# A change to a kernel

A Trainium2 kernel in raw Bass. Each change is traced through the code before it is run; then its result is given, and at the end why.

## The inputs

The reference program's inputs, by name, type and shape:

~~~text
x: float32 [8, 100, 128]
ctx_1024: float32 [8, 1444, 128]
fside_BxSxS2_0: float32 [8, 100, 1444]
fside_Bx16xSxS2_0: float32 [8, 16, 100, 1444]
fside_SxS2_0: float32 [100, 1444]
mask_BxS2_bk0: bool [8, 1444]
mask_BxSxS2_ik1: int32 [8, 100, 1444]
mask_BxS2_bf0: bool [8, 1444]
g_xattn: float32 [4]
g_ffn: float32 [4]
L0_xattn_g1: float32 [128]
L0_xattn_b1: float32 [128]
L0_xattn_g2: float32 [128]
L0_xattn_b2: float32 [128]
L0_xattn_Wq: float32 [128, 1024]
L0_xattn_Wkv: float32 [128, 2048]
L0_xattn_Wout: float32 [1024, 128]
L0_ffn_Ws1: float32 [128, 64]
L0_ffn_Ws2: float32 [64, 128]
L0_ffn_W1: float32 [8, 128, 64]
L0_ffn_W2: float32 [8, 64, 128]
L0_ffn_Wr: float32 [128, 8]
L1_xattn_wq_k: float32 [128, 128]
L1_xattn_wq_b: float32 [128]
L1_xattn_wk_k: float32 [128, 128]
L1_xattn_wk_b: float32 [128]
L1_xattn_wv_k: float32 [128, 128]
L1_xattn_wv_b: float32 [128]
L1_xattn_wo_k: float32 [128, 128]
L1_xattn_wo_b: float32 [128]
L1_ffn_w_gate: float32 [352, 128]
L1_ffn_w_up: float32 [352, 128]
L1_ffn_w_down: float32 [128, 352]
L2_xattn_Wq: float32 [128, 128]
L2_xattn_bq: float32 [128]
L2_xattn_Wk: float32 [128, 128]
L2_xattn_bk: float32 [128]
L2_xattn_Wv: float32 [128, 128]
L2_xattn_bv: float32 [128]
L2_xattn_Wo: float32 [128, 128]
L2_xattn_bo: float32 [128]
L2_ffn_gate_w: float32 [32, 128]
L2_ffn_gate_bias: float32 [32]
L2_ffn_expert_gate: float32 [32, 64, 128]
L2_ffn_expert_up: float32 [32, 64, 128]
L2_ffn_expert_down: float32 [32, 128, 64]
L2_ffn_shared_gate: float32 [128, 128]
L2_ffn_shared_up: float32 [128, 128]
L2_ffn_shared_down: float32 [128, 128]
L3_xattn_Wk: float32 [128, 128]
L3_xattn_Wv: float32 [128, 128]
L3_xattn_bv: float32 [128]
L3_xattn_Wq: float32 [128, 128]
L3_xattn_bq: float32 [128]
L3_xattn_Wo: float32 [128, 128]
L3_xattn_bo: float32 [128]
L3_ffn_w_gate: float32 [128, 8]
L3_ffn_c_fc: float32 [8, 128, 384]
L3_ffn_c_proj: float32 [8, 192, 128]
~~~

## The kernel

This version passes the check below. Parts that the changes do not touch are left out, as marked.

~~~python
from contextlib import ExitStack
import numpy as np
import concourse.bass as bass
from concourse import mybir
ALU = mybir.AluOpType
ACT = mybir.ActivationFunctionType
AX = mybir.AxisListType
F32 = mybir.dt.float32
I32 = mybir.dt.int32
U32 = mybir.dt.uint32
U8 = mybir.dt.uint8
B, T, S2, D = 8, 100, 1444, 128
P = 128
BANK = 512
KC = 121
NC_CTX = 12
LAST = S2 - (NC_CTX - 1) * KC
NH = 16
# ... lines 19 to 21 left out
def chunk_rows(c):
    return T if c == NC_CTX else (LAST if c == NC_CTX - 1 else KC)
def chunk_at(c):
    return S2 if c == NC_CTX else c * KC
# ... lines 26 to 28 left out
    def __init__(self, eng, sem, base=0):
        self.eng, self.sem, self.base, self.n = eng, sem, base, 0
# ... lines 31 to 34 left out
def wait_apart(eng, passed, sem, value):
    if not isinstance(value, int):
        value = eng.to_reg(value)
        eng.wait_ge(passed, 1)
    eng.wait_ge(sem, value)
class Scope:
    used = []
    def __init__(self, nc, name):
        self.nc, self.name, self.ctx = nc, name, ExitStack()
# ... lines 44 to 48 left out
    def sb(self, name, shape, dt=F32):
        return self.ctx.enter_context(self.nc.sbuf_tensor(f"{self.name}_{name}", shape, dt))
    def banks(self, name, n):
        return [self.ctx.enter_context(self.nc.psum_tensor(f"{self.name}_{name}{i}", [P, BANK], F32))
                for i in range(n)]
# ... lines 54 to 57 left out
def give_back(nc, used):
    nc.all_engine_barrier()
    nc.clear_and_free_semaphores(used)
    nc.all_engine_barrier()
    used.clear()
# ... lines 63 to 102 left out
def normalise(nc, K, name, XN, XT, affine=None, quant=False):
    X = K["X"]
# ... lines 105 to 171 left out
def fp4_round(nc, link, buf, out, src, rows=None):
# ... lines 173 to 179 left out
    link(v.tensor_reduce(sc, blk(src), AX.X, ALU.max, apply_absolute_value=True))
# ... lines 181 to 193 left out
def transposes(nc, K, name, jobs, loads=(), quants=(), products=None):
    NB = 4
    with Scope(nc, name) as s:
        q = quant_buffers(s, P, max(a.shape[-1] for a in quants)) if quants else None
        ps = s.banks("t", NB)
        ld, order, full = s.sem("loaded"), s.sem("dve_order"), s.sem("bank_full")
        act_done, dve_done, qd = s.sem("act_emptied"), s.sem("dve_emptied"), s.sem("quantised")
        with nc.Block() as block:
# ... lines 202 to 215 left out
                    nc.tensor.transpose(ps[n % NB][0:c, 0:r], src, K["ident"][0:r, 0:r]).then_inc(full, 1)
            def empty(eng, copy, par, done):
                for n in range(par, len(jobs), 2):
                    to, src = jobs[n]
                    r, c = src.shape
                    eng.wait_ge(full, n + 1)
# ... lines 222 to 226 left out
            def _(dve):
                if quants:
                    link = Link(dve, order)
                    dve.wait_ge(ld, 16 * len(loads))
                    for m in quants:
                        fp4_round(nc, link, q, m, m)
# ... lines 233 to 240 stand in the diff
    def after(self):
# ... lines 242 to 248 stand in the diff
        return step * len(self.jobs) + (self.start["full"] + self.index[name] + 1)
    def emptied(self, step, name, engine):
        n = sum(e == engine for _, e in self.jobs[:self.index[name] + 1])
        return step * self.total[engine] + (self.start[engine] + n)
    def before(self, step, engine):
        return step * (len(self.jobs) if engine == "full" else self.total[engine]) + self.start[engine]
def attention(nc, K, kind, W, ins, ctxT_dram):
    H = 1 if kind == 3 else NH
    G = max(H // 4, 1)
    GW = min(H, 4)
    keys = S2 + T if kind == 0 else S2
    NCH = NC_CTX + (kind == 0)
# ... lines 261 to 267 stand in the diff
        job_chunks[2].append(NC_CTX)
    X = K["X"]
    gate = K["gate"][0:T, kind:kind + 1]
    if kind == 0:
        part_a = [("C0", "a"), ("C1", "a"), ("C2", "a")]
        part_b = [("X0", "v"), ("X1", "a"), ("X2", "v"), ("Q0", "a"), ("Q1", "v"), ("Q2", "a"), ("Q3", "v")]
    else:
        part_a = [("K0", "a"), ("K1", "v"), ("K2", "a")]
        part_b = [("V0", "v"), ("V1", "v"), ("V2", "v")]
        if kind == 1:
# ... lines 278 to 294 stand in the diff
        V = [sb(f"V{i}", [KC, NCH, D]) for i in range(2)]
        Qs = [sb(f"Q{i}", [P, H, T]) for i in range(2)]
        bias = [sb(f"bias{i}", [T, keys]) for i in range(2)]
        prob = sb("prob", [T, NP, keys])
        pT = sb("pT", [KC, 2, NCH, GW, T])
        mpart, nmax = sb("mpart", [T, 2, H, U]), sb("nmax", [T, 2, H])
        RW = 32 if kind in (1, 2) else 1
        den, rden = sb("den", [T, 2, H]), sb("rden", [T, 2, H * RW])
        R = sb("R", [P, GW * T])
        Y = [sb(f"Y{i}", [P, GW * T]) for i in range(2)]
        upd = sb("upd", [T, D])
        if kind == 0:
            cn = sb("ctx", [KC, NC_CTX, D])
            stage = sb("ctxT", [P, S2])
            keep = sb("keep", [T, S2], U8)
            st, mv, rs = sb("st", [KC, NC_CTX, 6]), sb("mv", [KC, NC_CTX, 2]), sb("rs", [KC, NC_CTX])
        else:
            ctxT = sb("ctxT", [P, S2])
        if kind == 1:
            mask = sb("mask", [T, S2], I32)
            Gp = sb("group", [T, S2])
            GT = [sb(f"GT{i}", [KC, NC_CTX, T]) for i in range(2)]
# ... lines 317 to 323 stand in the diff
        ld_const, stored = sem("const_loaded"), sem("ctxT_stored")
        bias_ready = sem("bias_ready")
        side_ready = sem("pool_ready")
        score_full = sem("score_full")
        score_used = sem("score_used")
        max_ready = sem("max_ready")
        prob_ready = sem("prob_ready")
        rden_ready = sem("rden_ready")
        ring_full, act_out, dve_out = sem("ring_full"), sem("act_emptied"), sem("dve_emptied")
# ... lines 333 to 336 left out
        ln, var_ready, rstd_ready, rs_order, xn_ready = (sem("ln"), sem("var_ready"), sem("rstd_ready"),
                                                         sem("rs_order"), sem("xn_ready"))
        out_of = {"a": act_out, "v": dve_out}
        NSIDE = 2 if kind == 0 else 1
        with nc.Block() as block:
            @block.sync
            def _(sp):
                if kind == 2:
                    sp.dma_start(attn[:], ins["fside_SxS2_0"]).then_inc(ld_const, 16)
                def load(step, b):
                    if kind == 0:
                        n = (NC_CTX - 1) * KC
                        sp.dma_start(cn[:, 0:NC_CTX - 1, :],
                                     ins["ctx_1024"][b, 0:n, :].rearrange("(c p) d -> p c d", p=KC)).then_inc(ld_ctx, 16)
                        sp.dma_start(cn[0:LAST, NC_CTX - 1, :], ins["ctx_1024"][b, n:S2, :]).then_inc(ld_ctx, 16)
                        sp.dma_start(keep[:], bcast_rows(ins["mask_BxS2_bk0"][b, :], T, S2)).then_inc(ld_mask, 16)
                    else:
                        sp.dma_start(ctxT[:], ctxT_dram[b]).then_inc(ld_ctx, 16)
                    if kind == 1:
                        sp.dma_start(mask[:], ins["mask_BxSxS2_ik1"][b]).then_inc(ld_mask, 16)
                        sp.dma_start(Gp[:], ins["fside_BxSxS2_0"][b]).then_inc(ld_g, 16)
                    if kind == 2:
                        sp.dma_start(pad[:], bcast_rows(ins["mask_BxS2_bf0"][b, :], T, S2)).then_inc(ld_mask, 16)
# ... lines 360 to 383 stand in the diff
                    if kind == 0:
                        wait_apart(pool, ready, var_ready, (step + 1) * NC_CTX)
                        nc.gpsimd.tensor_scalar(rs[:], mv[:, :, 1], EPS, None, ALU.add).then_inc(rs_order, 1)
                        pool.wait_ge(rs_order, step + 1)
                        nc.gpsimd.tensor_tensor(rs[:], rs[:], K["mhalf"][0:KC, 0:NC_CTX], ALU.pow).then_inc(rstd_ready, 1)
                        nc.gpsimd.tensor_copy(V[nxt][0:T, NC_CTX, :], W["lat"][:, b, :]).then_inc(side_ready, 1)
                        nc.gpsimd.tensor_copy(kT[nxt][:, S2:keys], W["latT"][:, bass.ds(b * T, T)]).then_inc(side_ready, 1)
                    elif kind == 3:
                        nc.gpsimd.tensor_copy(Qs[nxt][:, 0, :], W["q"][:, bass.ds(b * T, T)]).then_inc(side_ready, 1)
                    else:
                        q = W["q"][:, bass.ds(b * T, T)].rearrange("p (a t) -> p a t", a=1)
                        hm = K["hm"][:].rearrange("p (h a) -> p h a", a=1)
                        nc.gpsimd.tensor_tensor(Qs[nxt][:], q.broadcast_to([P, H, T]), hm.broadcast_to([P, H, T]),
                                                ALU.mult).then_inc(side_ready, 1)
                pool.wait_ge(ready, 1)
                side(0, 0, 0)
                with pool.Fori(0, B // 2) as i:
# ... lines 401 to 435 stand in the diff
                    pe.wait_ge(rden_ready, step * (G if kind == 0 else 1) + ((j if kind == 0 else 0) + 1))
                    for x in range(GW):
                        if kind in (0, 3):
                            r = rden[:, par, 4 * j + x:4 * j + x + 1].broadcast_to([T, P])
                        else:
                            r = rden[:, par, P * x:P * x + P]
                        i_ = nc.tensor.transpose(ps[:, x * T:(x + 1) * T], r, ident[0:T, 0:T])
                    i_.then_inc(ring_full, 1)
                def values(step, par, j):
                    last = GW * (j + 1) - 1
                    for e in "av":
                        if any(x == e for _, x in t_jobs(last)):
                            pe.wait_ge(out_of[e], ring.emptied(step, (last, 2), e))
                    if kind == 0 and j:
                        pe.wait_ge(y_ready, step * G + j)
                    slot = par if kind == 3 else j % 2
                    for c in range(NCH):
                        kc = chunk_rows(c)
# ... lines 454 to 463 left out
                def output(step, j):
                    pe.wait_ge(y_ready, step * (G if kind == 0 else 1) + ((j if kind == 0 else 0) + 1))
                    for x in range(GW):
                        if kind == 0:
                            n, w, y = 4 * j + x, W["vo"][:, 4 * x + j, :], Y[j % 2]
                        else:
                            n, w, y = x, W["o"][:, x, :], Y[0]
# ... lines 471 to 551 stand in the diff
                def out(rg, step, name):
                    act.wait_ge(ring_full, rg.full(step, name))
                    return r_ps[rg.bank(name)]
                def turned(step, par, h):
                    for (name, e) in t_jobs(h):
                        if e != "a":
                            continue
                        ch = job_chunks[name[1]]
                        j, g = h // 4, h % 4
                        slot = par if kind == 3 else j % 2
                        ps = out(ring, step, name)
                        if kind != 3 and j >= 2 and h % 4 < 2:
                            act.wait_ge(av_full, step * G + (j - 1))
                        nc.scalar.copy(pT[:, slot, ch[0]:ch[0] + len(ch), g, :],
                                       ps[0:KC, 0:len(ch) * T].rearrange("p (c t) -> p c t", t=T)).then_inc(act_out, 1)
                def expo(step, par, h):
                    act.wait_ge(max_ready, step * H + (h + 1))
                    p = prob[:, (h + par * H) % NP, :]
                    nc.scalar.activation(p, p, ACT.Exp, bias=nmax[:, par, h:h + 1],
                                         accum_out=den[:, par, h:h + 1]).then_inc(prob_ready, 1)
                def spread(step, j):
                    ps = out(ring, step, f"R{j}")
                    if kind == 0 and j:
                        act.wait_ge(y_ready, step * G + j)
                    nc.scalar.copy(R[:], ps[:, 0:GW * T]).then_inc(act_out, 1)
                def projected(rg, step, load_no, nxt, part):
                    for name, e in part:
# ... lines 579 to 593 left out
                        elif name[0] == "K":
                            i_ = nc.scalar.activation(kT[nxt][:, at[k]:at[k] + widths[k]], ps[:, 0:widths[k]],
                                                      ACT.Identity, bias=W["bk"][:, 0:1])
                        else:
                            i_ = nc.scalar.copy(GT[nxt][:, 4 * k:4 * k + 4, :],
                                                ps[0:KC, 0:4 * T].rearrange("p (c t) -> p c t", t=T))
# ... lines 600 to 627 stand in the diff
                        wait_apart(dve, ready, score_full, step * (H * U) + (m + 1))
                        i_ = v.tensor_tensor_reduce(prob[:, slot, at[u]:at[u] + widths[u]], s_ps[m % SB][0:T, 0:widths[u]],
# ... lines 630 to 644 stand in the diff
                        slot = par if kind == 3 else j % 2
                        ps = out(ring, step, name)
                        if kind != 3 and j >= 2 and h % 4 < 2:
                            dve.wait_ge(av_full, step * G + (j - 1))
                        to = pT[:, slot, ch[0]:ch[0] + len(ch), g, :]
                        src = ps[0:KC, 0:len(ch) * T].rearrange("p (c t) -> p c t", t=T)
                        if kind == 1:
                            if h == 0 and name[1] == 0:
                                dve.wait_ge(act_out, ring.before(step, "a"))
# ... lines 654 to 656 left out
                        i_.then_inc(dve_out, 1)
                def recip(step, par, j):
                    n = 4 * (j + 1) if kind == 0 else H
                    dve.wait_ge(prob_ready, step * H + n)
                    lo = n - 4 if kind == 0 else 0
                    v.reciprocal(rden[:, par, lo * RW:n * RW].rearrange("t (h r) -> t h r", r=RW),
                                 den[:, par, lo:n].rearrange("t (h r) -> t h r", r=1).broadcast_to([T, n - lo, RW])
                                 ).then_inc(rden_ready, 1)
# ... lines 665 to 670 left out
                def projected(rg, step, nxt, part):
# ... lines 672 to 703 left out
                def ln_stats(load_no, c):
                    if c == 0:
                        dve.wait_ge(ld_ctx, (load_no + 1) * 32)
                    v.bn_stats(st[:, c, :], cn[:, c, :]).then_inc(ln, 1)
                def ln_var(load_no, c):
                    wait_apart(dve, ready, ln, load_no * 25 + (c + 1))
                    v.bn_aggr(mv[:, c, :], st[:, c, :]).then_inc(var_ready, 1)
# ... lines 711 to 715 left out
                def ln_affine(load_no, nxt):
                    x = V[nxt][:, 0:NC_CTX, :]
                    g1, b1 = (W[k][0:KC, :].rearrange("p (a d) -> p a d", a=1).broadcast_to([KC, NC_CTX, D])
                              for k in ("g1", "b1"))
                    dve.wait_ge(ln, load_no * 25 + 24)
                    v.tensor_tensor(x, x, g1, ALU.mult).then_inc(ln, 1)
                    dve.wait_ge(ln, load_no * 25 + 25)
                    v.tensor_tensor(x, x, b1, ALU.add).then_inc(xn_ready, 1)
# ... lines 724 to 738 left out
                v.memset(upd[:], 0.0).then_inc(ready, 1)
                if kind == 0:
                    for c in range(NC_CTX):
                        ln_stats(0, c)
                    for c in range(NC_CTX):
                        ln_var(0, c)
                    for c in range(NC_CTX):
                        ln_apply(0, 0, c)
# ... lines 747 to 783 stand in the diff
                        else:
                            v.tensor_tensor(upd[:], out_ps[0:T, 0:D], W["bo"][0:T, :], ALU.add).then_inc(upd_ready, 1)
                            dve.wait_ge(upd_ready, n + 1)
                            src = upd[:]
                        v.scalar_tensor_tensor(out=X[:, n, :], in0=src, scalar=gate, in1=X[:, n, :],
                                               op0=ALU.mult, op1=ALU.add).then_inc(x_done, 1)
def queries(nc, K, name, w, bias_col, scale, XT, q):
    with Scope(nc, name) as s:
        ps = s.banks("q", 2)
        full, done = s.sem("full"), s.sem("done")
# ... lines 794 to 805 left out
def load(nc, name, loads):
    with Scope(nc, name) as s:
        ld = s.sem("loaded")
        with nc.Block() as block:
            @block.sync
            def _(sp):
                for to, src in loads:
                    sp.dma_start(to, src).then_inc(ld, 16)
                sp.wait_ge(ld, 16 * len(loads))
def col(ap):
    return ap.rearrange("(p a) -> p a", a=1)
def fold_heads(nc, K, W, wqT, wkT, wvT, wout):
    jobs = [(W["qk"], wqT, wkT, 0.125), (W["vo"], wvT, wout, 1.0)]
    with Scope(nc, "fold") as s:
        ps = s.banks("f", 4)
        full, done = s.sem("full"), s.sem("done")
# ... lines 822 to 857 left out
def route(nc, K, kind, XT, wr, gates, gate_bias=None):
    E = wr.shape[-1]
    with Scope(nc, f"route{kind}") as s:
        lg_ps, cnt_ps = s.banks("lg", 1)[0], s.banks("cnt", 1)[0]
        sc, ch, sel = s.sb("scores", [T, B, E]), s.sb("choice", [T, B, E]), s.sb("chosen", [T, B, E])
        top = s.sb("top", [T, B, 8])
        r1 = s.sb("r1", [T, B])
        full, act_done, order, cnt = s.sem("full"), s.sem("act_done"), s.sem("dve_order"), s.sem("counted")
# ... lines 866 to 886 left out
            before = s.sb("before", [T, B, E])
# ... lines 888 to 973 left out
def ffn(nc, K, kind, XT, units, width, rows, down, gates=None):
    NU, NCK = len(units), len(rows)
    X = K["X"]
# ... lines 977 to 980 left out
    ring = Ring([(k, "v" if len(groups) == 1 or k % 2 else "a") for k in range(len(groups))])
# ... lines 982 to 990 left out
        ready = s.sem("ready")
# ... lines 992 to 997 left out
        ring_full, act_out, dve_out = s.sem("ring_full"), s.sem("act_emptied"), s.sem("dve_emptied")
        out_full, x_done = s.sem("out_full"), s.sem("x_done")
        out_of = {"a": act_out, "v": dve_out}
# ... lines 1001 to 1099 left out
def layer0(nc, K, ins, ctxT_dram):
    with Scope(nc, "L0a") as s:
        W = {"qk": s.sb("qk", [P, NH, D]), "vo": s.sb("vo", [P, NH, D]), "g1": s.sb("g1", [P, D]),
             "b1": s.sb("b1", [P, D]), "lat": s.sb("lat", [T, B, D]), "latT": s.sb("latT", [P, B * T])}
        with Scope(nc, "L0w") as w:
            wq, wkv, wout = w.sb("wq", [P, 1024]), w.sb("wkv", [P, 2048]), w.sb("wout", [P, 8, D])
            wqT, wkT, wvT = w.sb("wqT", [P, 8, D]), w.sb("wkT", [P, 8, D]), w.sb("wvT", [P, 8, D])
            jobs = []
            for n in range(8):
                jobs.append((wqT[:, n, :], wq[:, n * D:(n + 1) * D]))
                jobs.append((wkT[:, n, :], wkv[:, n * D:(n + 1) * D]))
                jobs.append((wvT[:, n, :], wkv[:, 1024 + n * D:1024 + (n + 1) * D]))
            transposes(nc, K, "L0t", jobs, [
                (wq[:], ins["L0_xattn_Wq"]), (wkv[:], ins["L0_xattn_Wkv"]),
                (wout[:], ins["L0_xattn_Wout"].rearrange("(n p) d -> p n d", p=P)),
                (W["g1"][:], bcast_rows(ins["L0_xattn_g1"], P, D)), (W["b1"][:], bcast_rows(ins["L0_xattn_b1"], P, D))])
# ... lines 1116 to 1121 stand in the diff
        load(nc, "L0l", [
            (up[:, 0:512].rearrange("d (e f) -> d e f", e=8), ins["L0_ffn_W1"].rearrange("e d f -> d e f")),
            (up[:, 512:576], ins["L0_ffn_Ws1"]), (wr[:], ins["L0_ffn_Wr"]),
            (down[:, 0:4, :], ins["L0_ffn_W2"].rearrange("e f d -> (e f) d").rearrange("(c p) d -> p c d", p=P)),
# ... lines 1126 to 1130 left out
def plain_attention(nc, K, kind, ins, ctxT_dram, names, turned):
    wq_n, wk_n, wv_n, wo_n, bq_n, bk_n, bv_n, bo_n = names
    with Scope(nc, f"L{kind}a") as s:
        wq, wk, wv, wo = (s.sb(n, [P, D]) for n in ("wq", "wk", "wv", "wo"))
        W = {"k": wk, "v": wv, "bk": s.sb("bk", [P, 1]), "bv": s.sb("bv", [P, D]), "bo": s.sb("bo", [P, D]),
# ... lines 1136 to 1152 left out
        with Scope(nc, f"L{kind}an") as n_:
            XN, XT = n_.sb("XN", [T, B, D]), n_.sb("XT", [P, B * T])
# ... lines 1155 to 1157 left out
def layer1_ffn(nc, K, ins):
    I = 352
    with Scope(nc, "L1f") as s:
        up, down = s.sb("up", [P, 2, I]), s.sb("down", [P, 3, D])
        XN, XT = s.sb("XN", [T, B, D]), s.sb("XT", [P, B * T])
        rows = [128, 128, 96]
        with Scope(nc, "L1w") as w:
            raw, rawd = w.sb("raw", [P, 6, D]), w.sb("rawd", [P, I])
            loads, jobs, quants = [(rawd[:], ins["L1_ffn_w_down"])], [], []
# ... lines 1167 to 1178 left out
def layer2_ffn(nc, K, ins):
    E, I = 32, 64
    N = E * I // P
    with Scope(nc, "L2f") as s:
# ... lines 1183 to 1185 left out
        with Scope(nc, "L2w") as w:
            rg, ru, rd, rr = w.sb("rg", [P, N + 1, D]), w.sb("ru", [P, N + 1, D]), w.sb("rd", [P, N + 1, P]), w.sb("rr", [E, D])
            loads, jobs = [(rr[:], ins["L2_ffn_gate_w"]), (gb[:], bcast_rows(ins["L2_ffn_gate_bias"], T, E))], []
# ... lines 1189 to 1199 left out
        with Scope(nc, "L2n") as n_:
            XN = n_.sb("XN", [T, B, D])
# ... lines 1202 to 1207 left out
def layer3_ffn(nc, K, ins):
    E, F = 8, 192
    with Scope(nc, "L3f") as s:
        fc, down, wr = s.sb("fc", [P, E, 2 * F]), s.sb("down", [P, E * F // P, D]), s.sb("wr", [P, E])
        gates, XT, XN = s.sb("gates", [T, B, E]), s.sb("XT", [P, B * T]), s.sb("XN", [T, B, D])
        load(nc, "L3l", [(fc[:], ins["L3_ffn_c_fc"].rearrange("e d f -> d e f")), (wr[:], ins["L3_ffn_w_gate"]),
                         (down[:], ins["L3_ffn_c_proj"].rearrange("e f d -> (e f) d").rearrange("(c p) d -> p c d", p=P))])
        normalise(nc, K, "ln3f", XN, XT)
        route(nc, K, 3, XT, wr[:], gates)
        units = [(fc[:, 2 * k:2 * k + 2, 0:F], fc[:, 2 * k:2 * k + 2, F:2 * F], 2 * k * F, 2 * F, (2 * k, 2 * k + 2))
                 for k in range(E // 2)]
        ffn(nc, K, 3, XT, units, E * F, [P] * (E * F // P), down, gates)
def flamingo(nc, ins, out):
    with Scope(nc, "k") as s:
        K = {"X": s.sb("X", [T, B, D]), "gate": s.sb("gate", [P, 8]), "ident": s.sb("ident", [P, P]),
             "hm": s.sb("hm", [P, NH]), "jm": s.sb("jm", [P, 4]), "lt4": s.sb("lt4", [P, 4, 4]),
             "lt8": s.sb("lt8", [P, 8, 8]), "tri": s.sb("tri", [T, T]), "ones": s.sb("ones", [T, T]),
             "mhalf": s.sb("mhalf", [P, 16])}
        ctxT_dram = nc.dram_tensor("ctxT", [B, P, S2], F32, kind="Internal").ap()
        K["zero"] = ins["zero"]
        constants(nc, K, ins)
        load(nc, "x", [(K["X"][:], ins["x"].rearrange("b t d -> t b d"))])
        layer0(nc, K, ins, ctxT_dram)
        give_back(nc, Scope.used)
        n1 = [f"L1_xattn_{n}" for n in ("wq_k", "wk_k", "wv_k", "wo_k", "wq_b", "wk_b", "wv_b", "wo_b")]
# ... lines 1233 to 1247 stand in the diff
    from concourse.bass_utils import run_bass_kernel_spmd
    nc = bacc.Bacc("TRN2", target_bir_lowering=False, num_devices=1)
    arrays, ins = {}, {}
    for name, a in inputs.items():
# ... lines 1252 to 1255 left out
        ins[name] = nc.dram_tensor(f"in_{name}", a.shape, mybir.dt.from_np(a.dtype), kind="ExternalInput").ap()
    arrays["in_zero"] = np.zeros(P, np.float32)
    ins["zero"] = nc.dram_tensor("in_zero", [P], F32, kind="ExternalInput").ap()
# ... lines 1259 to 1262 left out
~~~

## The check

Each version is built for the chip and then run in the instruction-level simulator with its race detector on. The run must end, and the outputs must be finite and agree with the reference within bounds. A version can fail by a data race, a semaphore race, a deadlock, NaN or inf, wrong values, a read of memory that it has not written, or a refusal by the build. The simulator fills memory that was never written with NaN and refuses most reads of bytes that still belong to an earlier tile.

## Change 1, to the kernel above

~~~diff
--- before.py
+++ after.py
@@ -233,8 +233,8 @@
                     nc.vector.memset(q["rc"][:, 0:1], 0.0).then_inc(qd, 1)
                 empty(dve, nc.vector.tensor_copy, 1, dve_done)
 class Ring:
-    def __init__(self, jobs, start=None):
-        self.jobs = list(jobs)
+    def __init__(self, jobs, start=None, banks=2):
+        self.jobs, self.banks = list(jobs), banks
         self.index = {name: n for n, (name, _) in enumerate(self.jobs)}
         self.total = {e: sum(x == e for _, x in self.jobs) for e in "av"}
         self.start = start or {"a": 0, "v": 0, "full": 0}
@@ -242,7 +242,7 @@
         return {"a": self.start["a"] + self.total["a"], "v": self.start["v"] + self.total["v"],
                 "full": self.start["full"] + len(self.jobs)}
     def bank(self, name):
-        return self.index[name] % 2
+        return self.index[name] % self.banks
     def engine(self, name):
         return self.jobs[self.index[name]][1]
     def full(self, step, name):
@@ -261,7 +261,7 @@
     widths = [386] * 4 if kind == 0 else [482, 482, 480]
     U = len(widths)
     at = [sum(widths[:u]) for u in range(U)]
-    SB = 3 if kind == 3 else 4
+    SB, NR = 3, 3
     NP = 2 if kind == 3 else 4
     job_chunks = [list(range(4 * k, 4 * k + 4)) for k in range(3)]
     if kind == 0:
@@ -278,17 +278,34 @@
             part_b = [("V0", "v"), ("G0", "a"), ("V1", "v"), ("G1", "a"), ("V2", "v"), ("G2", "a")]
     def t_jobs(n):
         return [((n, k), "v" if kind == 1 or (3 * n + k) % 2 else "a") for k in range(3)]
-    body = []
-    for s in range(2, H):
-        body += t_jobs(s - 2)
-        if kind == 0 and s % 4 == 2 and s > 2:
-            body.append((f"R{s // 4 - 1}", "a"))
-    body += part_a
-    for n in range(max(H - 2, 0), H):
-        body += t_jobs(n)
-    body += [(f"R{G - 1}", "a")] + part_b
-    first = Ring(part_a + part_b)
-    ring = Ring(body, first.after())
+    LAG = 2 if H > 1 else 1
+    steps = range(LAG, H + LAG)
+    plan = {s: [] for s in steps}
+    if kind == 0:
+        for x, s in zip(part_a, (4, 5, 7)):
+            plan[s].append(x)
+        for x, s in zip(part_b, (13, 14, 15, 8, 9, 11, 12)):
+            plan[s].append(x)
+    elif kind == 3:
+        plan[LAG] = part_a + part_b
+    else:
+        for k, x in enumerate(part_a):
+            plan[3 + k].append(x)
+        for k, x in enumerate(part_b):
+            plan[6 + k].append(x)
+    def group_at(s):
+        if s == H + LAG - 1:
+            return G - 1
+        return s // 4 - 1 if s % 4 == 2 and s > 2 else None
+    body = list(part_a + part_b) if kind == 3 else []
+    for s in steps:
+        body += t_jobs(s - LAG)
+        if (kind == 0 or group_at(s) == G - 1) and group_at(s) is not None:
+            body.append((f"R{group_at(s)}", "a"))
+        if kind != 3:
+            body += plan[s]
+    first = Ring(part_a + part_b, banks=NR)
+    ring = Ring(body, first.after(), banks=NR)
     with Scope(nc, f"attn{kind}") as s_:
         sb, sem = s_.sb, s_.sem
         kT = [sb(f"kT{i}", [P, keys]) for i in range(2)]
@@ -317,7 +334,7 @@
         if kind == 2:
             pad = sb("pad", [T, S2], U8)
             attn = sb("attn", [T, S2])
-        s_ps, r_ps = s_.banks("score", SB), s_.banks("ring", 2)
+        s_ps, r_ps = s_.banks("score", SB), s_.banks("ring", NR)
         o_ps, out_ps = s_.banks("av", 1)[0], s_.banks("out", 1)[0]
         ready = sem("ready")
         ld_ctx, ld_mask, ld_g = sem("ctx_loaded"), sem("mask_loaded"), sem("group_loaded")
@@ -360,24 +377,34 @@
                 def store(rg, step, b):
                     wait_apart(sp, ready, act_out, rg.emptied(step, "C2", "a"))
                     sp.dma_start(ctxT_dram[b], stage[:]).then_inc(stored, 16)
+                def used(rg, step, load_no):
+                    last = max((x for x, _ in part_a + part_b if x[0] != "Q"), key=lambda x: rg.index[x])
+                    wait_apart(sp, ready, ring_full, rg.full(step, last))
+                    if kind == 0:
+                        wait_apart(sp, ready, ln, load_no * 25 + 24)
+                    if kind != 3:
+                        wait_apart(sp, ready, bias_ready, load_no + 1)
                 sp.wait_ge(ready, 1)
                 load(0, 0)
                 if kind == 0:
                     store(first, 0, 0)
+                used(first, 0, 0)
+                load(1, 1)
                 with sp.Fori(0, B // 2) as i:
                     for par in range(2):
                         n = i * 2 + par
-                        b = sp.snap((n + 1) % B)
-                        wait_apart(sp, ready, ring_full, ring.before(n, "full"))
+                        b1, b2 = sp.snap((n + 1) % B), sp.snap((n + 2) % B)
                         if kind == 0:
-                            wait_apart(sp, ready, ln, n * 25 + 24)
-                        if kind != 3:
-                            wait_apart(sp, ready, bias_ready, n + 1)
-                        load(n + 1, b)
-                        if kind == 0:
-                            store(ring, n, b)
+                            store(ring, n, b1)
+                        used(ring, n, n + 1)
+                        load(n + 2, b2)
                 if kind == 0:
                     sp.wait_ge(stored, 16 * (B + 1))
+                sp.wait_ge(ld_ctx, (B + 2) * (32 if kind == 0 else 16))
+                if kind != 3:
+                    sp.wait_ge(ld_mask, (B + 2) * 16)
+                if kind == 1:
+                    sp.wait_ge(ld_g, (B + 2) * 16)
             @block.gpsimd
             def _(pool):
                 def side(step, b, nxt):
@@ -401,35 +428,34 @@
                     for par in range(2):
                         n = i * 2 + par
                         b = pool.snap((n + 1) % B)
-                        wait_apart(pool, ready, score_full, n * (H * U) + 1)
+                        wait_apart(pool, ready, score_full, n * (H * U) + ((LAG * U if kind == 0 else 0) + 1))
                         side(n + 1, b, 1 - par)
             @block.tensor
             def _(pe):
                 ident = K["ident"]
                 def job(rg, step, name):
                     n = rg.index[name]
-                    if n >= 2:
-                        prev, e = rg.jobs[n - 2]
+                    if n >= NR:
+                        prev, e = rg.jobs[n - NR]
                         pe.wait_ge(out_of[e], rg.emptied(step, prev, e))
-                    return r_ps[n % 2]
-                def scores(step, par, h):
-                    for u in range(U):
-                        m = h * U + u
-                        if m >= SB:
-                            pe.wait_ge(score_used, step * (H * U) + (m - SB + 1))
-                        i_ = nc.tensor.matmul(s_ps[m % SB][0:T, 0:widths[u]], Qs[par][:, h, :],
-                                              kT[par][:, at[u]:at[u] + widths[u]], start=True, stop=True)
-                        i_.then_inc(score_full, 1)
-                def turn(step, par, h):
-                    pe.wait_ge(prob_ready, step * H + (h + 1))
+                    return r_ps[n % NR]
+                def scores(step, par, h, u):
+                    m = h * U + u
+                    if m >= SB:
+                        pe.wait_ge(score_used, step * (H * U) + (m - SB + 1))
+                    i_ = nc.tensor.matmul(s_ps[m % SB][0:T, 0:widths[u]], Qs[par][:, h, :],
+                                          kT[par][:, at[u]:at[u] + widths[u]], start=True, stop=True)
+                    i_.then_inc(score_full, 1)
+                def turn(step, par, h, k):
+                    if k == 0:
+                        pe.wait_ge(prob_ready, step * H + (h + 1))
                     slot = (h + par * H) % NP
-                    for k in range(3):
-                        ps = job(ring, step, (h, k))
-                        for x, c in enumerate(job_chunks[k]):
-                            kc, c0 = chunk_rows(c), chunk_at(c)
-                            i_ = nc.tensor.transpose(ps[0:kc, x * T:(x + 1) * T], prob[:, slot, c0:c0 + kc],
-                                                     ident[0:T, 0:T])
-                        i_.then_inc(ring_full, 1)
+                    ps = job(ring, step, (h, k))
+                    for x, c in enumerate(job_chunks[k]):
+                        kc, c0 = chunk_rows(c), chunk_at(c)
+                        i_ = nc.tensor.transpose(ps[0:kc, x * T:(x + 1) * T], prob[:, slot, c0:c0 + kc],
+                                                 ident[0:T, 0:T])
+                    i_.then_inc(ring_full, 1)
                 def spread(step, par, j):
                     name = f"R{j}"
                     ps = job(ring, step, name)
@@ -471,81 +497,75 @@
                         i_ = nc.tensor.matmul(out_ps[0:T, 0:D], y[:, x * T:(x + 1) * T], w, start=(n == 0),
                                               stop=(n == (H if kind == 0 else GW) - 1))
                     i_.then_inc(folded, 1)
-                def project_a(rg, step, load_no, nxt):
-                    pe.wait_ge(ld_ctx, (load_no + 1) * (32 if kind == 0 else 16))
-                    for k in range(3):
-                        if kind == 0:
-                            ps = job(rg, step, f"C{k}")
-                            for c in range(4 * k, 4 * k + 4):
-                                kc = chunk_rows(c)
-                                i_ = nc.tensor.transpose(ps[:, (c - 4 * k) * KC:(c - 4 * k) * KC + kc],
-                                                         cn[0:kc, c, :], ident[0:kc, 0:kc])
-                            i_.then_inc(ring_full, 1)
-                        else:
-                            ps = job(rg, step, f"K{k}")
-                            nc.tensor.matmul(ps[:, 0:widths[k]], W["k"][:], ctxT[:, at[k]:at[k] + widths[k]],
-                                             start=True, stop=True).then_inc(ring_full, 1)
-                def project_b(rg, step, load_no, nxt, b):
-                    if kind == 0:
+                def project(rg, step, load_no, nxt, b, name):
+                    what, k = name[0], int(name[1])
+                    chunks = range(4 * k, 4 * k + 4)
+                    if name == "C0" or name == "K0":
+                        pe.wait_ge(ld_ctx, (load_no + 1) * (32 if kind == 0 else 16))
+                    if name == "X0":
                         pe.wait_ge(xn_ready, load_no + 1)
-                        for k in range(3):
-                            ps = job(rg, step, f"X{k}")
-                            for c in range(4 * k, 4 * k + 4):
-                                kc = chunk_rows(c)
-                                i_ = nc.tensor.transpose(ps[:, (c - 4 * k) * KC:(c - 4 * k) * KC + kc],
-                                                         V[nxt][0:kc, c, :], ident[0:kc, 0:kc])
-                            i_.then_inc(ring_full, 1)
-                        for k in range(4):
-                            ps = job(rg, step, f"Q{k}")
-                            for g in range(4):
-                                i_ = nc.tensor.matmul(ps[:, g * T:(g + 1) * T], W["qk"][:, 4 * g + k, :],
-                                                      W["latT"][:, bass.ds(b * T, T)], start=True, stop=True)
-                            i_.then_inc(ring_full, 1)
-                        return
-                    for k in range(3):
-                        ps = job(rg, step, f"V{k}")
-                        for c in range(4 * k, 4 * k + 4):
+                    if name == "G0":
+                        pe.wait_ge(ld_g, (load_no + 1) * 16)
+                    ps = job(rg, step, name)
+                    if what in "CX":
+                        for x, c in enumerate(chunks):
+                            kc = chunk_rows(c)
+                            src = (cn if what == "C" else V[nxt])[0:kc, c, :]
+                            i_ = nc.tensor.transpose(ps[:, x * KC:x * KC + kc], src, ident[0:kc, 0:kc])
+                    elif what == "Q":
+                        for g in range(4):
+                            i_ = nc.tensor.matmul(ps[:, g * T:(g + 1) * T], W["qk"][:, 4 * g + k, :],
+                                                  W["latT"][:, bass.ds(b * T, T)], start=True, stop=True)
+                    elif what == "K":
+                        i_ = nc.tensor.matmul(ps[:, 0:widths[k]], W["k"][:], ctxT[:, at[k]:at[k] + widths[k]],
+                                              start=True, stop=True)
+                    else:
+                        for x, c in enumerate(chunks):
                             kc, c0 = chunk_rows(c), chunk_at(c)
-                            i_ = nc.tensor.matmul(ps[0:kc, (c - 4 * k) * D:(c - 4 * k + 1) * D], ctxT[:, c0:c0 + kc],
-                                                  W["v"][:], start=True, stop=True)
-                        i_.then_inc(ring_full, 1)
-                        if kind == 1:
-                            ps = job(rg, step, f"G{k}")
-                            if k == 0:
-                                pe.wait_ge(ld_g, (load_no + 1) * 16)
-                            for c in range(4 * k, 4 * k + 4):
-                                kc, c0 = chunk_rows(c), chunk_at(c)
-                                i_ = nc.tensor.transpose(ps[0:kc, (c - 4 * k) * T:(c - 4 * k + 1) * T],
-                                                         Gp[:, c0:c0 + kc], ident[0:T, 0:T])
-                            i_.then_inc(ring_full, 1)
+                            if what == "V":
+                                i_ = nc.tensor.matmul(ps[0:kc, x * D:(x + 1) * D], ctxT[:, c0:c0 + kc], W["v"][:],
+                                                      start=True, stop=True)
+                            else:
+                                i_ = nc.tensor.transpose(ps[0:kc, x * T:(x + 1) * T], Gp[:, c0:c0 + kc],
+                                                         ident[0:T, 0:T])
+                    i_.then_inc(ring_full, 1)
+                def operands(rg, step, load_no):
+                    for e in "av":
+                        names = [x for x, who in part_a + part_b if who == e]
+                        last = max(names, key=lambda x: rg.index[x])
+                        pe.wait_ge(out_of[e], rg.emptied(step, last, e))
+                    pe.wait_ge(side_ready, (load_no + 1) * NSIDE)
                 pe.wait_ge(ready, 1)
-                project_a(first, 0, 0, 0)
-                project_b(first, 0, 0, 0, 0)
+                for name, _ in part_a + part_b:
+                    project(first, 0, 0, 0, 0, name)
+                operands(first, 0, 0)
+                for h in range(LAG):
+                    for u in range(U):
+                        scores(0, 0, h, u)
                 with pe.Fori(0, B // 2) as i:
                     for par in range(2):
                         n = i * 2 + par
-                        pe.wait_ge(act_out, ring.before(n, "a"))
-                        pe.wait_ge(dve_out, ring.before(n, "v"))
-                        pe.wait_ge(side_ready, (n + 1) * NSIDE)
-                        for s in range(H):
-                            scores(n, par, s)
-                            if s >= 2:
-                                turn(n, par, s - 2)
-                            if s % 4 == 2 and s > 2:
-                                j = s // 4 - 1
-                                if kind == 0:
+                        b = pe.snap((n + 1) % B)
+                        if kind == 3:
+                            for name, _ in part_a + part_b:
+                                project(ring, n, n + 1, 1 - par, b, name)
+                        for s in steps:
+                            if s == H:
+                                operands(ring, n, n + 1)
+                            for u in range(U):
+                                scores(n + s // H, par ^ (s // H), s % H, u)
+                                if u < 3:
+                                    turn(n, par, s - LAG, u)
+                            j = group_at(s)
+                            if j is not None:
+                                if kind == 0 or j == G - 1:
                                     spread(n, par, j)
                                 values(n, par, j)
-                            if kind == 0 and s in (8, 12):
+                            if kind != 3:
+                                for name, _ in plan[s]:
+                                    project(ring, n, n + 1, 1 - par, b, name)
+                            if kind == 0 and s in (8, 12, 16):
                                 output(n, s // 4 - 2)
-                        project_a(ring, n, n + 1, 1 - par)
-                        if kind == 0:
-                            output(n, 2)
-                        for h in range(max(H - 2, 0), H):
-                            turn(n, par, h)
-                        spread(n, par, G - 1)
-                        values(n, par, G - 1)
-                        project_b(ring, n, n + 1, 1 - par, (n + 1) % B)
                         output(n, G - 1)
             @block.scalar
             def _(act):
@@ -600,28 +620,29 @@
                         i_.then_inc(act_out, 1)
                 act.wait_ge(ready, 1)
                 projected(first, 0, 0, 0, part_a + part_b)
+                for h in range(LAG):
+                    expo(0, 0, h)
                 with act.Fori(0, B // 2) as i:
                     for par in range(2):
                         n = i * 2 + par
-                        for s in range(H):
-                            if s >= 2:
-                                turned(n, par, s - 2)
-                            if kind == 0 and s % 4 == 2 and s > 2:
-                                spread(n, s // 4 - 1)
-                            expo(n, par, s)
-                        projected(ring, n, n + 1, 1 - par, part_a)
-                        for h in range(max(H - 2, 0), H):
-                            turned(n, par, h)
-                        spread(n, G - 1)
-                        projected(ring, n, n + 1, 1 - par, part_b)
+                        if kind == 3:
+                            projected(ring, n, n + 1, 1 - par, part_a + part_b)
+                        for s in steps:
+                            turned(n, par, s - LAG)
+                            j = group_at(s)
+                            if j is not None and (kind == 0 or j == G - 1):
+                                spread(n, j)
+                            if kind != 3:
+                                projected(ring, n, n + 1, 1 - par, plan[s])
+                            expo(n + s // H, par ^ (s // H), s % H)
             @block.vector
             def _(dve):
                 v = nc.vector
-                def masked(step, par, h):
+                def masked(step, par, h, between, last=None):
                     if h == 0 and kind != 3:
                         dve.wait_ge(bias_ready, step + 1)
-                    if h >= NP:
-                        dve.wait_ge(ring_full, ring.full(step, (h - NP, 2)))
+                    if last is not None:
+                        dve.wait_ge(ring_full, ring.full(*last))
                     slot = (h + par * H) % NP
                     for u in range(U):
                         m = h * U + u
@@ -630,15 +651,16 @@
                                                     bias[par][:, at[u]:at[u] + widths[u]], 1.0, -FLT_MAX,
                                                     ALU.add, ALU.max, mpart[:, par, h, u:u + 1])
                         i_.then_inc(score_used, 1)
+                        between(u)
                     dve.wait_ge(score_used, step * (H * U) + (h + 1) * U)
                     v.tensor_reduce(nmax[:, par, h:h + 1], mpart[:, par, h, :], AX.X, ALU.max,
                                     negate=True).then_inc(max_ready, 1)
                 def out(rg, step, name):
                     dve.wait_ge(ring_full, rg.full(step, name))
                     return r_ps[rg.bank(name)]
-                def turned(step, par, h):
+                def turned(step, par, h, only=(0, 1, 2)):
                     for (name, e) in t_jobs(h):
-                        if e != "v":
+                        if e != "v" or name[1] not in only:
                             continue
                         ch = job_chunks[name[1]]
                         j, g = h // 4, h % 4
@@ -747,37 +769,41 @@
                     ln_affine(0, 0)
                 build_bias(0, 0)
                 projected(first, 0, 0, part_a + part_b)
+                for h in range(LAG):
+                    masked(0, 0, h, lambda u: None)
                 with dve.Fori(0, B // 2) as i:
                     for par in range(2):
                         n = i * 2 + par
-                        for s in range(H):
-                            masked(n, par, s)
-                            if s >= 2:
-                                turned(n, par, s - 2)
+                        if kind == 3:
+                            projected(ring, n, 1 - par, part_a + part_b)
+                        for s in steps:
+                            last = (n, (s - NP, 2)) if s >= NP and H > 1 else None
+                            masked(n + s // H, par ^ (s // H), s % H, lambda u: turned(n, par, s - LAG, (u,)), last)
                             if kind == 0:
                                 if s % 4 == 1 and s > 1:
                                     recip(n, par, s // 4 - 1)
                                 if s % 4 == 3 and s > 3:
                                     divide(n, s // 4 - 1)
-                                if 1 <= s <= 6:
-                                    ln_stats(n + 1, 2 * s - 2)
-                                    ln_stats(n + 1, 2 * s - 1)
-                                if 7 <= s <= 12:
-                                    ln_var(n + 1, 2 * s - 14)
-                                    ln_var(n + 1, 2 * s - 13)
-                                if s >= 14:
-                                    for c in range(6 * (s - 14), 6 * (s - 13)):
+                                if 2 <= s <= 5:
+                                    for c in range(3 * (s - 2), 3 * (s - 1)):
+                                        ln_stats(n + 1, c)
+                                if 6 <= s <= 7:
+                                    for c in range(6 * (s - 6), 6 * (s - 5)):
+                                        ln_var(n + 1, c)
+                                if 9 <= s <= 10:
+                                    for c in range(6 * (s - 9), 6 * (s - 8)):
                                         ln_apply(n + 1, 1 - par, c)
+                                if s == 11:
+                                    ln_affine(n + 1, 1 - par)
                             if s == 7:
                                 build_bias(n + 1, 1 - par)
-                        projected(ring, n, 1 - par, part_a)
-                        for h in range(max(H - 2, 0), H):
-                            turned(n, par, h)
-                        recip(n, par, G - 1)
-                        if kind == 0:
-                            ln_affine(n + 1, 1 - par)
+                            if s == H and kind in (1, 2):
+                                recip(n, par, G - 1)
+                            if kind != 3:
+                                projected(ring, n, 1 - par, plan[s])
+                        if kind == 3:
+                            recip(n, par, 0)
                         divide(n, G - 1)
-                        projected(ring, n, 1 - par, part_b)
                         dve.wait_ge(folded, (n + 1) * (G if kind == 0 else 1))
                         if kind == 0:
                             src = out_ps[0:T, 0:D]
@@ -1116,6 +1142,8 @@
             fold_heads(nc, K, W, wqT, wkT, wvT, wout)
         normalise(nc, K, "ln0a", W["lat"], W["latT"], affine=(ins["L0_xattn_g2"], ins["L0_xattn_b2"]))
         attention(nc, K, 0, W, ins, ctxT_dram)
+    if STOP == 0:
+        return
     with Scope(nc, "L0f") as s:
         up, down, wr = s.sb("up", [P, 576]), s.sb("down", [P, 5, D]), s.sb("wr", [P, 8])
         XN, XT, gates = s.sb("XN", [T, B, D]), s.sb("XT", [P, B * T]), s.sb("gates", [T, B, 8])
@@ -1233,15 +1261,17 @@
         n2 = [f"L2_xattn_{n}" for n in ("Wq", "Wk", "Wv", "Wo", "bq", "bk", "bv", "bo")]
         n3 = ["L3_xattn_Wq", "L3_xattn_Wk", "L3_xattn_Wv", "L3_xattn_Wo", "L3_xattn_bq", None, "L3_xattn_bv",
               "L3_xattn_bo"]
-        plain_attention(nc, K, 1, ins, ctxT_dram, n1, False)
-        layer1_ffn(nc, K, ins)
-        give_back(nc, Scope.used)
-        plain_attention(nc, K, 2, ins, ctxT_dram, n2, True)
-        layer2_ffn(nc, K, ins)
-        give_back(nc, Scope.used)
-        plain_attention(nc, K, 3, ins, ctxT_dram, n3, True)
-        layer3_ffn(nc, K, ins)
+        steps = [lambda: plain_attention(nc, K, 1, ins, ctxT_dram, n1, False),
+                 lambda: layer1_ffn(nc, K, ins),
+                 lambda: plain_attention(nc, K, 2, ins, ctxT_dram, n2, True),
+                 lambda: layer2_ffn(nc, K, ins),
+                 lambda: plain_attention(nc, K, 3, ins, ctxT_dram, n3, True),
+                 lambda: layer3_ffn(nc, K, ins)]
+        for f in steps[:max(STOP - 1, 0)]:
+            f()
+            if 'ffn' in f.__code__.co_names[0]: give_back(nc, Scope.used)
         load(nc, "y", [(out.rearrange("b t d -> t b d"), K["X"][:])])
+STOP, START = 7, 0
 _SKIP = ("fside_Bx16xSxS2_0",)
 def kernel(**inputs):
     import concourse.bacc as bacc
~~~

### Trace

1. The diff, in order.
 - `Ring` gains `banks`; `bank` becomes `index % banks`.
 - `SB, NR = 3, 3`: three score banks and three ring banks.
 - `LAG`, `steps`, `plan`, `group_at`, `body`: the job order in the ring changes, and the projections for the next batch are spread over `s`.
 - sync: `used`, loads two batches ahead into the single `cn`/`ctxT`/`keep`/`mask`/`Gp`, plus final waits on `ld_ctx`, `ld_mask`, `ld_g`.
 - gpsimd: the threshold of the `score_full` wait.
 - tensor: `scores` and `turn` per piece, `project`, `operands`; the first `LAG` heads of the next step are scored inside the current step. The waits on `ring.before` at the loop top go.
 - scalar and vector: the same shifted order; `masked` takes `between` and `last`.
 - `STOP`, a list of lambdas, and `give_back` chosen by `co_names`.

2. Banks and driver. Score 3, ring 3, `av` 1 and `out` 1 make 8 banks of 2 KiB, exactly the PSUM size. `STOP` is 7, so `steps[:6]` runs all six stages. The only global each lambda visibly names is its function, so `co_names[0]` is `plain_attention` or `layerN_ffn`, and `give_back` follows each ffn. `STOP == 0` is false. This closes.

3. Loads. Do two loads in flight share a buffer or a count? `used(first, 0, 0)` precedes `load(1, 1)`. For kind 0 `last` is `X2`, and PE reached it after the C transposes read `cn`. `ln >= load_no*25+24` covers 12 `bn_stats` and the 12 following increments before `ln_affine` raises 25. `bias_ready` covers `keep`. In kind 1 `last` is `G2`, so `Gp` and `ctxT` are finished. The loads number 1+1+8 = 10, and the final wait is `(B + 2)*32`. `store(ring, n, b1)` needs only `C2`, emptied at s=7, so it blocks nothing. The lines in which ScalarE waits for `stored` are left out. Closed as far as printed.

4. Ring reuse. `job` waits for the job three earlier in the same step. What covers the first three of the next step? At s=17, `values(n, par, G-1)` waits for `(15,2)` per engine, and `output(n, G-1)` waits for `y_ready`, which comes from `divide` after the spread. The next ring job of kinds 0 to 2 comes at s=2 of the next iteration, behind these on PE. In kind 3 the projections also follow `output`. The body of `divide` is left out, so the link from R's copy to `y_ready` is not printed; nothing printed contradicts it.

5. Prob slots, kind 0, NP=4. At s=16, `masked(n+1, ., 0)` writes slot 0, last held by head 12, and `last=(n,(12,2))` is waited for. At s=17 it is head 13. Heads 2 and 3 of the next step pass no `last`; they need heads 14 and 15 turned. DVE ends each iteration with `wait_ge(folded, (n+1)*G)`, and PE folds after `turn(15)`. Closed by that `folded` wait.

6. Pool. For kind 0 `side` waits for `n*64 + 8 + 1`, the first score of head 2, which PE issues in iteration n after `values(n-1, ., 3)`. So `V[nxt]` and `kT[nxt]` are free. For kinds 1 and 2 it waits for the first score of step n, issued after the scores of step n-1 that read that `Qs`. Closed.

7. Progress in kind 0. At s=5 DVE runs `recip(0)`, at s=6 PE runs `spread`/`values(0)`, at s=7 `divide(0)`, at s=8 `output(0)`. The last group is `recip(3)` at s=17 after `masked(n+1,1)`, whose scores PE issued before its `spread(3)`. LN runs stats 2-5, var 6-7, apply 9-10, affine 11, and `X0` at 13 waits for `xn_ready`. No cycle appears.

8. Score banks across the step boundary. The guard is
 `if m >= SB: pe.wait_ge(score_used, step * (H * U) + (m - SB + 1))`.
 For the next step's head 0, m=0,1,2 carry no wait. What proves DVE has read the previous contents?
 Kind 0: U=4, m=61,62,63 sit in banks 1, 2, 0. `operands` at s==16 waits for the last `v` job, `X2`, planned at s=15. DVE empties it after `masked(n, par, 15)`, which itself ends with `wait_ge(score_used, step*64 + 64)`. So banks 0 to 2 are free. Closed for kind 0 by `X2` being at s=15.

9. Kinds 1 and 2: U=3, H*U=48. Head 15 has m=45,46,47 in banks 0,1,2. Next-step m=0,1,2 use banks 0,1,2. PE in iteration n at s=15:
 - m=45 waits for 48n+43, then `turn(13,0)` waits for `prob_ready` of head 13;
 - m=46 waits for 48n+44, then `turn(13,1)`;
 - m=47 waits for 48n+45, then `turn(13,2)`.
 The value 48n+45 means that m=44 has been read. Bank 0, holding m=45, needs 48n+46.
 Then s=16 runs `operands(ring, n, n + 1)`. The last `v` job is `V2`, at s=10 in kind 1 (`plan[6 + k]`, k=4) and s=8 in kind 2. The last `a` job is `G2` at s=11 in kind 1, `K2` at s=5 in kind 2. `side_ready` comes from the first score of step n. None of these reaches head 15.

10. Could another wait cover it? `job` for `(13,k)` waits for `(12,k)`, which DVE or ACT empties in iteration s=14. `values` last ran at s=14 and waits for `(11,2)`. `prob_ready` for head 13 does not reach head 15 either. So PE issues `scores(n+1, par^1, 0, 0)`, writing bank 0, with nothing proving that DVE read m=45 there. The old loop top waited on `dve_out, ring.before(n, "v")`, which followed all of the step's `masked` calls; that wait has been removed.

11. Does the overlap occur in time? After m=44 DVE still has `turned(12, (2,))` in kind 1 (all `v`), the wait, the `tensor_reduce` for `nmax`, and then m=45 with 482 columns from PSUM. PE has only `turn(13,2)`, four small transposes, between m=47 and the next m=0. PE therefore reaches bank 0 before or during the read. The Trainium skill's PSUM page says that a TensorE write with a VectorE access in one bank × quadrant is a hardware error, not arbitrated.

12. The same gap at m=1: `turn(14,0)` in kind 1 waits for `(13,0)`, which DVE empties after m=45, not after 46. m=2 follows `turn(14,1)`, which waits for `(13,1)`, emptied after m=46, not after 47. All three are one read short. Kind 3 is closed: `operands` there waits for `V2`, which DVE empties in this iteration after the previous iteration's `masked`, whose final `score_used` wait covers all three banks.

13. Weighing. Kind 0 traces clean on the printed lines. The first fault is in layer 1 attention, step 0, s=16: a PE write of score bank 0 unordered with DVE's `tensor_tensor_reduce` read of m=45. It depends on no rare schedule, since no wait links the two. Wrong values would follow, but the race detector should meet the unordered access first. The forecast is a data race on a PSUM score bank.

Verdict before the run: it fails with a data race (chance of passing: 4 in 100).

### Result

The version failed with a data race.

~~~text
PsumBankConflict: PSUM bank conflict (core 0): DVE READ(attn1_score0) and the earlier PE WRITE(attn1_score0) both use PSUM bank 0, partitions 0-31, and nothing orders them: the earlier instruction is PE instruction #3819 and engine DVE is only synchronized with PE instructions through #3804.
Prior Instruction I-5803 :  PE Matmult wait:S[attn1_pool_ready]>=R[PE_tmp_5159] out=[dt.float32@attn1_score0_set:[[512, 100], [1, 482]]] in=[dt.float32@attn1_kT1_set:[[1444, 128], [1, 482]], dt.float32@attn1_Q1_set:[[1600, 128], [1, 100]]] start_tensor_calc=True stop_tensor_calc=True tile_size=(128, 128) tile_position=(0, 0)  update:S[attn1_score_full]++1
Current Instruction I-7472 : DVE TENSOR_TENSOR_REDUCE_ADD_MAX wait:S[attn1_score_full]>=R[DVE_tmp_7468] out=[dt.float32@attn1_prob_set+4332:[[5776, 100], [1, 482]], dt.float32@attn1_mpart_set+45:[[96, 100], [1, 1]]] in=[dt.float32@attn1_score0_set:[[512, 100], [1, 482]], dt.float32@attn1_bias0_set:[[1444, 100], [1, 482]], -340282346638528860000000000000000000000, 1] isa_opcode=174 verify=True op_name=TENSOR_TENSOR_REDUCE_ADD_MAX rd1_en=True subdim=0 shape=CustomDveShape.TTSS imm2=0.0 row=1 perf_max=0 stateful=False 
~~~

## Trying a fix

Steps 9 and 12 found it: PE #3819, step 1's m=0 using kT1 and Q1, meets DVE's m=45 read (mpart+45) in attn1_score0; DVE knows PE only through #3804. `scores` must wait for three pieces earlier across steps, at m=0, 1, 2.

~~~diff
--- before.py
+++ after.py
@@ -442,5 +442,5 @@
                 def scores(step, par, h, u):
                     m = h * U + u
-                    if m >= SB:
+                    if m >= SB or not isinstance(step, int):
                         pe.wait_ge(score_used, step * (H * U) + (m - SB + 1))
                     i_ = nc.tensor.matmul(s_ps[m % SB][0:T, 0:widths[u]], Qs[par][:, h, :],
~~~

In the loop, pieces 0 to 2 always belong to step n+1, so for kind 1 the existing formula demands counts 48(n+1)-2 to 48(n+1), proving m=45 to 47 read. The prologue passes integer 0 and skips it. DVE needs only turns PE has already issued, so no cycle appears. Kind 3 waits for reads from the previous iteration. No bank or semaphore is added; the remaining risk is a fault in layers 1 to 3 that this one hid. Chance of passing: 82 in 100.

The patched version passed the check.

The run confirms the added waits and shows no second fault behind this one; the patched version was not run on a chip. The patch cures the fault, giving up only PE's freedom to start early. "three pieces earlier" is false as the need in kind 0: with U=4, m=0 waits for m=61, while bank 0 last held m=63, which the `X2` wait covers. By the code, a `score_used` wait in `operands` for all reads of the step before would serve too (not run).

## Why change 1 failed

The deciding rule is on the Trainium skill's PSUM page: a PE write and a VectorE access to one bank and quadrant must be ordered. Before the change each step began with `pe.wait_ge(dve_out, ring.before(n, "v"))`, which followed every `masked` of the step before. A chip is exposed too, to a collision or to head 15's scores overwritten before being read (not run).

The trace in hindsight. Steps 9 and 10 decided it, and they hold. The message confirms that pair: `bias0` on the DVE side and `kT1`/`Q1` on the PE side put it in an iteration with par 0, though the message does not print the step number. The result settles step 11's question of timing: the PE write came before the DVE read. Step 12's gaps for m=1 and m=2, and the same gap in kind 2, are not named by the message; the patched version adds their waits as well. Step 4 rested on the left-out body of `divide`, and step 3 on the left-out wait for `stored`.

To carry over. When software pipelining moves the next step's first writes ahead of the barrier at the loop top, recompute for each bank which read of the previous step must be counted, and check that a guard such as `m >= SB` does not skip that wait. Do it per layer kind, since another wait may cover one and not the next.
